# A change to a kernel

A Trainium2 kernel in raw Bass for eight cores. Each change is traced through the code before it is run; then its result is given, and at the end why.

## The inputs

From the reference program:

~~~python
kernel_name = 'mk_conv_preact_d2_conv_nchw96_61ad1a'
~~~

The reference program's inputs, by name, type and shape, before any split over the cores:

~~~text
x: float32 [2, 96, 96, 96]
L0_conv_W_in: float32 [96, 384]
L0_conv_b_in: float32 [384]
L0_conv_w_dw: float32 [192, 1, 3, 3]
L0_conv_b_dw: float32 [192]
L0_conv_A_log: float32 [768, 16]
L0_conv_Dp: float32 [768]
L0_conv_W_x: float32 [768, 38]
L0_conv_W_delta: float32 [6, 768]
L0_conv_b_delta: float32 [768]
L0_conv_ln_g: float32 [192]
L0_conv_ln_b: float32 [192]
L0_conv_W_out: float32 [192, 96]
L1_conv_xw: float32 [256, 96]
L1_conv_xb: float32 [256]
L1_conv_bcw: float32 [512, 96]
L1_conv_bcb: float32 [512]
L1_conv_dw: float32 [256, 96]
L1_conv_db: float32 [256]
L1_conv_yw: float32 [256, 256]
L1_conv_yb: float32 [256]
L1_conv_mw: float32 [256, 1024]
L1_conv_mb: float32 [256]
L1_conv_gw: float32 [256, 1024]
L1_conv_gb: float32 [256]
L1_conv_ow: float32 [96, 256]
L1_conv_ob: float32 [96]
~~~

## The kernel

This version passes the check below. Parts that the changes do not touch are left out, as marked.

~~~python
from contextlib import ExitStack
import concourse.bass as bass
from concourse import mybir
F32, F32R = mybir.dt.float32, mybir.dt.float32r
ALU = mybir.AluOpType
ACT = mybir.ActivationFunctionType
C, H, W = 96, 96, 96
L = H * W
D = 192
N = 16
EPS = 1e-5
BATCHES, CORES = 2, 8
QUARTERS = CORES // BATCHES
R4 = 4 * W
NR = L // R4
HH = H // 2
PW = W + 2
XR = 5
XB = (HH + 2) // XR
Z_EARLY = 3
SET_AT = {NR // 2 - 5: 0, NR // 2 - 2: 1}
T = 512
# ... lines 23 to 48 stand in the diff
DIRS = (0, 2, 1, 3)
SW = 2 * R4
NS = L // SW
HRING, CRING = 6, 2
LQ = L // QUARTERS
PIECES = 6
TM = LQ // PIECES
YRING = 3
K_ID, K_REV, K_GM, K_MEAN, K_EPS, K_ONE = 0, 128, 256, 256 + C, 384 + C, 385 + C
K_END = K_ONE + 1
ARENA = 48000
ENGINES = 5
def vmamba_then_s6(nc, x, win, wdw, wdv, v192, wxp, alog, dp, wdel, wout, w1, b1, yw, yb, wt, bm, ow, ob, const, inner,
                   pick, out):
    ctx = ExitStack()
    with ctx:
        def sb(name, shape):
            return ctx.enter_context(nc.sbuf_tensor(name, shape, F32))
        def sem(name):
            return ctx.enter_context(nc.semaphore(name))
        u_d = nc.dram_tensor("u_d", [D, L], F32).ap()
        bc_d = nc.dram_tensor("bc_d", [2, N, T], F32).ap()
        z_d = nc.dram_tensor("z_d", [D, L], F32).ap()
        yf_d = nc.dram_tensor("yf_d", [D, L], F32).ap()
        yb_d = nc.dram_tensor("yb_d", [D, L], F32).ap()
# ... lines 74 to 76 left out
        cst = sb("cst", [128, K_END])
        ident = cst[:, K_ID:K_ID + 128]
        flip = cst[:, K_REV:K_REV + 128]
# ... lines 80 to 84 left out
        wz = sb("wz", [C, D])
        wzs = sb("wzs", [C, D])
        bzs = sb("bzs", [128, 2])
        taps = sb("taps", [128, 2, 9])
        vec = sb("vec", [128, 8])
        wx = sb("wx", [128, 2, 3, XC])
        wdl = sb("wdl", [97, KT * 128])
        aneg = sb("aneg", [128, N * KT])
# ... lines 93 to 99 stand in the diff
        gn = sb("gn", [C, 8])
        b1t = sb("b1t", [128, 8])
        b1s = sb("b1s", [128, 8])
        nb1 = sb("nb1", [128, 2])
        zero = sb("zero", [128, 1])
        ybt = sb("ybt", [128, 2])
        bmt = sb("bmt", [128, 4])
        bmf = sb("bmf", [128, 4])
        owt = sb("owt", [128, 2, C])
        obt = sb("obt", [C, 1])
        arena = sb("arena", [128, ARENA])
        arena_at = nc.sbuf_base - 4 * ARENA
        def lay(at, sizes):
            out_ = []
            for n in sizes:
                out_.append(arena[:, at:at + n])
                at += n
            assert at <= ARENA, at
            return out_
# ... lines 119 to 131 left out
        (p_mf,) = lay(ARENA - 8 * 512, [8 * 512])
# ... lines 133 to 135 left out
        step = 6 * PW + 4
        at_rows = ARENA - 8 * 512 - 1904
        at_taps = at_rows + 4 * step
        x_rows_hi = [part_at(f"x_rows_hi_{q}", at_rows + q * step, [C + 1, 6, PW]) for q in range(2)]
# ... lines 140 to 160 stand in the diff
        o_rs = o_rs.rearrange("p (q t) -> p q t", q=2)
        o_sq = o_sq.rearrange("p (q j t) -> p q j t", q=2, j=2)
        o_n = o_n.rearrange("p (q j t) -> p q j t", q=N_RING, j=2)
        o_g, o_z = (v.rearrange("p (q j t) -> p q j t", q=q, j=2) for v, q in ((o_g, G_RING), (o_z, LATE_RING)))
        second, l_0 = lay(0, [2 * L, 2 * L])
# ... lines 166 to 183 left out
        m_g, m_p = (v.rearrange("p (j t) -> p j t", j=2) for v in lay(at_tail, [2 * TM, 2 * TM]))
        at_y_hi, at_y_lo = at_tail + 4 * TM, len(late) * PIECE
        y_hi, y_lo = ([part_at(f"y_{i}_{q}", at + q * 2 * PIECE, [128, 2 * NDIR, TM]) for q in range(2)]
                      for i, at in enumerate((at_y_hi, at_y_lo)))
        assert at_y_hi + 4 * PIECE <= ARENA and at_y_lo + 4 * PIECE <= at_first
        c_weights = l_w[:, 3 * LAT:4 * LAT]
        x_hi, x_lo = (part_at(f"x_{i}", at_first + i * PIECE, [C, NDIR, TM]) for i in range(2))
# ... lines 191 to 197 stand in the diff
        weights_in = sem("weights_in")
        merge_parts_in = [sem(f"merge_parts_in_{half}") for half in range(2)]
        norm_weights_in = sem("norm_weights_in")
        image_in = [sem(f"image_in_{half}") for half in range(2)]
# ... lines 202 to 236 left out
        u_in = [sem(f"u_in_{q}") for q in range(2)]
        u_reversed = sem("u_reversed")
# ... lines 239 to 270 stand in the diff
        post_z_in = [sem(f"post_z_in_{q}") for q in range(LATE_RING)]
        post_ways_sum = sem("post_ways_sum")
# ... lines 273 to 318 left out
        def barrier(eng, index):
            eng.drain().then_inc(phase_done, 1)
            eng.wait_ge(phase_done, ENGINES * (index + 1))
        def wait(eng, semaphore, count):
            if count > 0:
                eng.wait_ge(semaphore, count)
        def is_state(g):
            return 0 <= g < NCH * N
        def piece(step, table):
            for m in (step // N + 1, (step + LEAD) // N + 1):
# ... lines 329 to 339 stand in the diff
        def conv_rows(r):
            return p_xp[:, 4 * r:4 * r + 6, :]
        def backward(v, s):
            return v[:, ::-1][:, s * SW:(s + 1) * SW]
        def columns(v, i, width, back=False):
            at = bass.ds(W - width - i * width if back else i * width, width)
# ... lines 346 to 359 left out
        post = [*range(1, NCH - 1), 0, NCH - 1]
# ... lines 361 to 370 left out
        def _(sp):
# ... lines 372 to 403 left out
            def store_set(set_):
# ... lines 405 to 410 left out
                else:
                    for half in range(2):
                        sp.wait_ge(sets_silu, 3 + half)
                        rows = slice(half * HH // 2, (half + 1) * HH // 2)
# ... lines 415 to 433 left out
            for q in range(2):
                sp.wait_ge(z_stored[q], 32 * NCH // 2)
            barrier(sp, 0)
            def load_u(m):
                wait(sp, du_ready, KT * (m - 1))
                wait(sp, xdbl_psum, m - 1)
                u, fwd, bwd = uu[:, m % 2], bass.ds(m * T, T), bass.ds(L - T - m * T, T)
                for to, of in ((u[:, 0, :], u_d[0:128, fwd]), (u[0:64, 1, :], u_d[128:D, fwd]),
                               (u[:, 2, :], u_d[0:128, bwd]), (u[64:128, 3, :], u_d[128:D, bwd])):
                    sp.dma_start(to, of).then_inc(u_in[m % 2], 16)
            def store_b(m):
# ... lines 445 to 460 stand in the diff
            load_u(1)
            store_b(0)
            for c in range(NCH):
                for p in range(N // 2):
                    spread_b(c, p)
                    if p == 0 and c + 2 < NCH:
                        load_u(c + 2)
                if c + 1 < NCH:
# ... lines 469 to 471 left out
            def load_sums(c):
                at, q = bass.ds(post[c] * T, T), in_slot(c)
# ... lines 474 to 485 stand in the diff
            def load_later_sums(c):
                if c:
                    load_sums(c)
            def load_late(c):
                at, late = bass.ds(post[c] * T, T), c % LATE_RING
                wait(sp, post_gated, 2 * (c - LATE_RING + 1))
                sp.dma_start(o_z[:, late, 0, :], z_d[0:128, at]).then_inc(post_z_in[late], 16)
                sp.dma_start(o_z[0:64, late, 1, :], z_d[128:D, at]).then_inc(post_z_in[late], 16)
                sp.dma_start(xr[:, at], x[0, :, at]).then_inc(post_z_in[late], 16)
# ... lines 495 to 515 left out
        def _(pool):
            pool.memset(p_xp, 0.0).then_inc(pads_zeroed, 1)
            pool.wait_ge(taps_high, 1)
            pool.tensor_tensor(taps_lo, p_wa, taps_hi.bitcast(F32), ALU.subtract).then_inc(taps_split, 1)
            for r in range(NR // 2):
                pool.wait_ge(rows_high, r + 1)
                wait(pool, conv_psum, r - 1)
# ... lines 523 to 576 stand in the diff
                for j, n_ in halves:
                    pool.wait_ge(post_scaled, 2 * c + j + 1)
                    norm = o_n[0:n_, c % N_RING, j, :]
                    pool.tensor_tensor(norm, norm, o_z[0:n_, c % LATE_RING, j, :], ALU.mult).then_inc(post_gated, 1)
# ... lines 581 to 588 left out
            def gather(to, rows, column, arrived):
                numbers = bass.IndirectOffsetOnAxis(ap=picked[0:to.shape[0], column:column + 1], axis=0)
                pool.indirect_dma_start(to, None, rows, numbers).then_inc(arrived, 16)
# ... lines 592 to 612 left out
        def _(act):
# ... lines 614 to 630 left out
            def silu_set(set_):
                for half in range(2):
                    act.wait_ge(tap_added, set_ * 18 + 17 + half)
                    rows = p_ac[:, set_, half * HH // 2:(half + 1) * HH // 2, :]
# ... lines 635 to 651 left out
            for r2 in range(NR // 4):
                for q in range(2):
# ... lines 654 to 659 left out
                    act.activation(p_us[:, q, :], bank[q][:, 0:R4], ACT.Silu, bias=vec[:, 6:7]).then_inc(silu_done, 1)
                    if r2 * 2 + q in SET_AT:
                        silu_set(SET_AT[r2 * 2 + q])
            barrier(act, 0)
            def copy_xdbl(m):
# ... lines 665 to 758 stand in the diff
                for j, n_ in halves:
                    act.wait_ge(post_centred, 2 * c + j + 1)
                    act.activation(o_sq[0:n_, c % 2, j, :], o_g[0:n_, c % G_RING, j, :], ACT.Square).then_inc(post_square, 1)
            def one_over_deviation(c):
                act.wait_ge(post_var, c + 1)
                wait(act, post_norm, 2 * (c - 1))
                act.activation(o_rs[:, c % 2, :], bank[2 + c % 2][:, :], ACT.Ln, bias=eps).then_inc(post_ln, 1)
                act.wait_ge(post_ln, c + 1)
                act.activation(o_rs[:, c % 2, :], o_rs[:, c % 2, :], ACT.Exp, scale=-0.5).then_inc(post_rstd, 1)
            def scale_norm(c):
                wait(act, post_out, c - N_RING + 1)
                for j, n_ in halves:
                    act.wait_ge(post_norm, 2 * c + j + 1)
                    act.activation(o_n[0:n_, c % N_RING, j, :], o_g[0:n_, c % G_RING, j, :], ACT.Identity,
                                   bias=vec[0:n_, 4 + j:5 + j], scale=vec[0:n_, 2 + j:3 + j]).then_inc(post_scaled, 1)
# ... lines 774 to 779 left out
            def gates(ct, r):
                i, at = ct * NR + r, slice(r * R4, (r + 1) * R4)
# ... lines 782 to 835 left out
        def _(dve):
# ... lines 837 to 885 left out
            for set_ in range(2):
                dve.wait_ge(projection_copied, XB * (set_ + 1))
                for tap in range(9):
                    for half in range(2):
                        r0, n_ = half * HH // 2, HH // 2
                        rows = p_ac[:, set_, r0:r0 + n_, :]
                        moved = p_x2[:, set_, r0 + tap // 3:r0 + tap // 3 + n_, tap % 3:tap % 3 + W]
                        if tap == 0:
                            dve.tensor_scalar(rows, moved, taps[:, set_, 0:1], None, ALU.mult).then_inc(tap_added, 1)
                        else:
                            dve.wait_ge(tap_added, set_ * 18 + (tap - 1) * 2 + half + 1)
                            dve.scalar_tensor_tensor(rows, moved, taps[:, set_, tap:tap + 1], rows, ALU.mult, ALU.add) \
                                .then_inc(tap_added, 1)
            barrier(dve, 0)
            dve.memset(xd[64:96, :], 0.0)
# ... lines 901 to 979 stand in the diff
                for j, n_ in halves:
                    dve.wait_ge(post_ways_sum, 2 * c + j + 1)
                    dve.scalar_tensor_tensor(o_g[0:n_, c % G_RING, j, :], o_in[0:n_, in_slot(c), 0, j, :], dsum[0:n_, j:j + 1],
                                             o_in[0:n_, in_slot(c), 1, j, :], ALU.mult, ALU.add).then_inc(post_sum, 1)
            def centre(c):
                dve.wait_ge(post_mean, c + 1)
                for j, n_ in halves:
                    g = o_g[0:n_, c % G_RING, j, :]
                    dve.tensor_tensor(g, g, bank[c % 2][0:n_, :], ALU.subtract).then_inc(post_centred, 1)
# ... lines 989 to 1013 left out
            def inputs(ct, r):
                i, at = ct * NR + r, slice(r * R4, (r + 1) * R4)
# ... lines 1016 to 1024 left out
            def scan(ct, d, s):
                n, at = turn_of[ct, d, s], slice(s * SW, (s + 1) * SW)
                before = turn_of[ct, d, s - 1] if s else None
                wait(dve, l1_stored[n % HRING], 16 * (n // HRING))
                wait(dve, l1_scanned, max(n - 1, before + 1 if s else 0))
                start = l_h[:, before % HRING, SW - 1:SW] if s else zero[:, :]
                if d < 2:
                    dve.wait_ge(l1_v, ct * NR + 2 * (s + 1) if d == 0 else (ct + 1) * NR)
                    a, v = ((backward(w, s) if d else w[:, at]) for w in (l_a[ct], l_v[ct]))
                else:
                    c = copy_of[ct, d, s]
                    dve.wait_ge(l1_columns_copied, c + 1)
                    a, v = (l_cp[:, c % CRING, i, ::-1 if d == 3 else 1] for i in ((0, 1) if ct == 0 else (1, 0)))
                dve.tensor_tensor_scan(l_h[:, n % HRING, :], a, v, start, ALU.mult, ALU.add).then_inc(l1_scanned, 1)
# ... lines 1039 to 1101 left out
        def _(pe):
# ... lines 1103 to 1126 left out
            def project_z(c):
                pe.wait_ge(z_bias, 1)
                wait(pe, z_silu, 2 * (c - 1))
                at = slice(c * T, (c + 1) * T)
# ... lines 1131 to 1137 left out
            for i in range(2 * XB):
# ... lines 1139 to 1141 left out
                if i < XB:
                    for half in range(2):
                        at = half * HH + row
                        mm = pe.matmul(bank[2 + i % 2][64 * half:64 * half + 64, 0:XR * PW], p_wi[:, 128:D],
                                       p_xp[:, at:at + XR, :].rearrange("p h w -> p (h w)"), start=True, stop=True)
                else:
                    mm = pe.matmul(bank[2 + i % 2][:, 0:XR * PW], p_wi[:, 0:128],
                                   p_xp[:, HH + row:HH + row + XR, :].rearrange("p h w -> p (h w)"), start=True, stop=True)
                mm.then_inc(projection_psum, 1)
            pe.wait_ge(taps_split, 1)
            pe.wait_ge(merge_bias, 1)
            for r2 in range(NR // 4):
                for q in range(2):
# ... lines 1155 to 1159 left out
                    for tap in range(9):
                        hi, lo = taps_hi[:, tap, :], taps_lo[:, tap, :]
                        xh, xl = (v[q][:, tap // 3:tap // 3 + 4, tap % 3:tap % 3 + W] for v in (x_rows_hi, x_rows_lo))
                        for i, (w, x_) in enumerate(((hi, xh), (hi, xl), (lo, xh))):
# ... lines 1164 to 1267 stand in the diff
                pe.matmul(to, w[0], v[:, 0, :], start=True, stop=False)
                return pe.matmul(to, w[1], v[0:64, 1, :], start=False, stop=True)
            def mean(c):
                pe.wait_ge(post_sum, 2 * (c + 1))
                wait(pe, post_centred, 2 * (c - 1))
                over_channels(bank[c % 2][:, :], ones, o_g[:, c % G_RING]).then_inc(post_mean, 1)
            def variance(c):
                pe.wait_ge(post_square, 2 * (c + 1))
                wait(pe, post_ln, c - 1)
                over_channels(bank[2 + c % 2][:, :], ones, o_sq[:, c % 2]).then_inc(post_var, 1)
            def project_out(c):
                pe.wait_ge(post_gated, 2 * (c + 1))
                wait(pe, x1_ready, c - 1)
                over_channels(bank[4 + c % 2][0:C, :], w_out, o_n[:, c % N_RING]).then_inc(post_out, 1)
# ... lines 1282 to 1285 left out
            def gate_bias():
                for j in range(8):
                    mm = pe.matmul(WB[1][:, j:j + 1], l_w[:, j * 128:(j + 1) * 128], gn[:, 0:1], start=True, stop=True)
# ... lines 1289 to 1353 left out
    order = [g * D + c for g in range(4) for c in range(128)]
    order += [g * D + 128 + c for g in (0, 2, 1, 3) for c in range(64)]
    order = np.array(order)
# ... lines 1357 to 1405 left out
        for piece in range(PIECES):
# ... lines 1407 to 1419 left out
~~~

## The check

Each version is built for the chip and then run in the instruction-level simulator with its race detector on. The run must end, and the outputs must be finite and agree with the reference within bounds. A version can fail by a data race, a semaphore race, a deadlock, NaN or inf, wrong values, a read of memory that it has not written, or a refusal by the build. The simulator fills memory that was never written with NaN and refuses most reads of bytes that still belong to an earlier tile.

## Change 1, to the kernel above

~~~diff
--- before.py
+++ after.py
@@ -23,26 +23,23 @@
 TB = T // 128
 NCH = L // T
 KT = 4 * D // 128
-KD = 4
-ORDER = (4, 5, 0, 1, 2, 3)
+HALF = KT // 2
+PAIRS = KT // 2
 UC = 384
 DTR, B0, C0, XC = 6, 32, 64, 80
 LEAD = 7
-DELTA_AT = {-4: 0, -1: 1, 1: 2, 4: 3, 7: 4, 9: 5}
+DELTA_AT = {2 * k: k for k in range(KT)}
 def later(table, steps):
     return {at + steps: what for at, what in table.items()}
-XDBL_AT, TURN_BC_AT = {-6: 0}, {3: 0}
-ABS_EXP_AT, LOG_AT, REST_AT, DT_AT, DU_AT = (later(DELTA_AT, steps) for steps in (1, 2, 4, 5, 6))
-TURN_AT = {4: 0, 7: 1}
-LAST_AT = 2
-BACK_AT = {6: 0, 9: 1, 11: 2}
+XDBL_AT, TURN_C_AT = {-3: 0}, {-2: 0}
+ABS_EXP_AT, LOG_AT, FINISH_AT, DU_AT = (later(DELTA_AT, steps) for steps in (0, 1, 2, 3))
+Y_OUT_AT = 1
 STEPS = range(-N - LEAD - 1, (NCH + 1) * N)
-EXP_ORDER, SCAN_ORDER = (4, 0, 1, 5, 2, 3), (0, 1, 4, 2, 3, 5)
-EXP_DONE, SCAN_DONE = ({k: order.index(k) + 1 for k in range(KT)} for order in (EXP_ORDER, SCAN_ORDER))
 ADD, SUM, MEAN, CENTRE, SQUARE, VAR, RSTD, NORM, SCALE, GATE, OUT, RESIDUAL = 0, 0, 1, 2, 2, 3, 4, 5, 5, 6, 7, 8
 LATE = GATE - 2
 LAST_LAG = RESIDUAL
 IN_RING, N_RING, G_RING, LATE_RING = 3, 3, 8, 4
+SC_RING = 4
 LAT = 256
 NPASS = LAT // 128
 NDIR = 4
@@ -93,7 +90,7 @@
         dps = sb("dps", [128, 2, 4])
         dsum = sb("dsum", [128, 2])
         carry = sb("carry", [128, N, KT])
-        bct = sb("bct", [128, 2, TB, 2 * N])
+        cct = sb("cct", [128, 3, TB, N])
         wo = sb("wo", [128, 2, C])
         bnst = sb("bnst", [C, NCH * 6])
         mv = sb("mv", [C, 2])
@@ -140,21 +137,15 @@
         x_rows_lo = [part_at(f"x_rows_lo_{q}", at_rows + (2 + q) * step, [C + 1, 6, PW]) for q in range(2)]
         taps_hi, taps_lo = (part_at(f"taps_{i}", at_taps + i * 9 * 128, [C + 1, 9, 128]) for i in range(2))
         assert at_taps + 2 * 9 * 128 <= ARENA
-        (dt, du, dut, duT, dbu, dA, h, bb, dg, sc, yT, uu, xd, ee, ll, qq, ys) = lay(0, [
-            2 * KT * T, 2 * KD * T, 2 * T, 2 * TB * 256, 2 * KD * T, 2 * 2 * T, 2 * KT * T, 4 * T, 2 * T, 2 * UC, 2 * TB * UC,
-            2 * 4 * T, T, 2 * T, 2 * T, 2 * T, 3 * T])
-        dt = dt.rearrange("p (q k t) -> p q k t", q=2, k=KT)
-        du = du.rearrange("p (q k t) -> p q k t", q=2, k=KD)
-        dut = dut.rearrange("p (k t) -> p k t", k=2)
-        duT = duT.rearrange("p (q b d) -> p q b d", q=2, b=TB)
-        dbu = dbu.rearrange("p (q k t) -> p q k t", q=2, k=KD)
-        dA = dA.rearrange("p (q k t) -> p q k t", q=2, k=2)
-        h = h.rearrange("p (q k t) -> p q k t", q=2, k=KT)
+        (dt, du, dbu, h, bb, sc, ee, ww, ll, ys, uu, xd) = lay(0, [
+            2 * KT * T, 2 * KT * T, 2 * KT * T, 2 * KT * T, 4 * T, SC_RING * UC, 2 * T, 2 * T, 2 * T, PAIRS * T,
+            2 * 4 * T, T])
+        dt, du, dbu, h = (v.rearrange("p (q k t) -> p q k t", q=2, k=KT) for v in (dt, du, dbu, h))
         bb = bb.rearrange("p (q i t) -> p q i t", q=2, i=2)
-        dg, sc, ee, ll, qq = (v.rearrange("p (q t) -> p q t", q=2) for v in (dg, sc, ee, ll, qq))
-        yT = yT.rearrange("p (q b c) -> p q b c", q=2, b=TB)
+        sc = sc.rearrange("p (q c) -> p q c", q=SC_RING)
+        ee, ww, ll = (v.rearrange("p (q t) -> p q t", q=2) for v in (ee, ww, ll))
         uu = uu.rearrange("p (q j t) -> p q j t", q=2, j=4)
-        ys = ys.rearrange("p (k t) -> p k t", k=3)
+        ys = ys.rearrange("p (k t) -> p k t", k=PAIRS)
         (o_g, o_sq, o_rs, o_n, o_z, o_in) = lay(L, [
             G_RING * 2 * T, 4 * T, 2 * T, N_RING * 2 * T, LATE_RING * 2 * T, IN_RING * 6 * T])
         o_in = o_in.rearrange("p (q i j t) -> p q i j t", q=IN_RING, i=3, j=2)
@@ -191,7 +182,7 @@
         c_hi, c_lo = (part_at(f"c_{i}", at_first + 2 * PIECE + i * LAT, [C, LAT]) for i in range(2))
         assert 2 * PIECE + 2 * LAT <= WEIGHTS
         bank = [ctx.enter_context(nc.psum_tensor(f"bank{i}", [128, T], F32)) for i in range(8)]
-        P, DA, DB, Y, DELTA, TURN = bank[0:2], bank[2:4], bank[4], bank[5], bank[6], bank[7]
+        P, DA, Y, MIX = bank[0:2], bank[2:4], bank[4:7], bank[7]
         WB = bank[6:8]
         ZP = (bank[4:6], bank[6:8])
         phase_done = sem("phase_done")
@@ -239,32 +230,25 @@
         xdbl_psum = sem("xdbl_psum")
         xdbl_copied = sem("xdbl_copied")
         B_stored = sem("B_stored")
-        BC_turned_psum = sem("BC_turned_psum")
-        BC_turned = sem("BC_turned")
+        C_turned_psum = sem("C_turned_psum")
+        C_turned = sem("C_turned")
         delta_psum = sem("delta_psum")
         abs_done = sem("abs_done")
         exp_neg_done = sem("exp_neg_done")
+        one_plus_exp = sem("one_plus_exp")
         ln_done = sem("ln_done")
-        rounded_one_plus_exp = sem("rounded_one_plus_exp")
-        log_rest_ready = sem("log_rest_ready")
-        softplus_main = sem("softplus_main")
+        softplus_head = sem("softplus_head")
+        softplus_rest = sem("softplus_rest")
         dt_ready = sem("dt_ready")
         du_ready = sem("du_ready")
-        duT_psum = sem("duT_psum")
-        duT_ready = sem("duT_ready")
         B_spread = [sem(f"B_spread_{q}") for q in range(2)]
-        diag_ready = sem("diag_ready")
-        dBu_by_tensor = sem("dBu_by_tensor")
-        dBu_by_pool = sem("dBu_by_pool")
+        dBu_ready = sem("dBu_ready")
         decay_ready = sem("decay_ready")
         scanned = sem("scanned")
         carry_kept = sem("carry_kept")
         h_turned = sem("h_turned")
-        y_added_by_vector = sem("y_added_by_vector")
-        y_scaled_by_scalar = sem("y_scaled_by_scalar")
-        y_added_by_tensor = sem("y_added_by_tensor")
-        y_last_block_copied = sem("y_last_block_copied")
-        y_turned_back = sem("y_turned_back")
+        y_scaled = sem("y_scaled")
+        y_added = sem("y_added")
         y_copied = sem("y_copied")
         y_stored = sem("y_stored")
         post_in = [sem(f"post_in_{q}") for q in range(IN_RING)]
@@ -329,11 +313,11 @@
                 if 0 <= m < NCH and step - (m - 1) * N in table:
                     return m, table[step - (m - 1) * N]
             return None
-        def back(step):
-            c, n = step // N - 1, step % N
-            return (c, BACK_AT[n]) if 0 <= c < NCH and n in BACK_AT else None
         def delta_bank(m, i):
-            return DA[1] if m == 0 and i % 2 else DELTA
+            return DA[1] if m == 0 and i % 2 else MIX
+        def u_of(m, k):
+            u = uu[:, m % 2]
+            return u[:, 2, ::-1] if k in (2, 3) else u[:, k // 4, :]
         def z_with(r):
             rest = NCH - Z_EARLY
             return range(Z_EARLY + rest * r // (NR // 2), Z_EARLY + rest * (r + 1) // (NR // 2))
@@ -445,16 +429,16 @@
                 sp.wait_ge(xdbl_copied, m + 1)
                 sp.dma_start(bc_d[m % 2], xd[B0:B0 + N, :]).then_inc(B_stored, 16)
             def store_y(c):
-                fwd, bwd = bass.ds(c * T, T), bass.ds(L - T - c * T, T)
-                sp.wait_ge(y_copied, 3 * (c + 1))
-                sp.dma_start(yf_d[0:128, fwd], ys[:, 0, :]).then_inc(y_stored, 16)
-                sp.dma_start(yb_d[0:128, bwd], ys[:, 1, :]).then_inc(y_stored, 16)
-                sp.dma_start(yf_d[128:D, fwd], ys[0:64, 2, :]).then_inc(y_stored, 16)
-                sp.dma_start(yb_d[128:D, bwd], ys[64:128, 2, :]).then_inc(y_stored, 16)
+                at = bass.ds(c * T, T)
+                sp.wait_ge(y_copied, PAIRS * (c + 1))
+                sp.dma_start(yf_d[0:128, at], ys[:, 0, :]).then_inc(y_stored, 16)
+                sp.dma_start(yb_d[0:128, at], ys[:, 1, :]).then_inc(y_stored, 16)
+                sp.dma_start(yf_d[128:D, at], ys[0:64, 2, :]).then_inc(y_stored, 16)
+                sp.dma_start(yb_d[128:D, at], ys[64:128, 2, :]).then_inc(y_stored, 16)
             def spread_b(c, p):
                 pair = c * (N // 2) + p
                 sp.wait_ge(B_stored, 16 * (c + 1))
-                wait(sp, dBu_by_pool, 4 * (pair - 1))
+                wait(sp, dBu_ready, 4 * (pair - 1))
                 sp.dma_start(bb[:, pair % 2, :, :], bc_d[c % 2, p * 2:p * 2 + 2, :].unsqueeze(0).broadcast_to([128, 2, T])) \
                     .then_inc(B_spread[pair % 2], 16)
             load_u(0)
@@ -474,12 +458,13 @@
                 wait(sp, post_sum, 2 * (c - IN_RING + 1))
                 if post[c] in (0, NCH - 1):
                     sp.wait_ge(y_stored, 64 * NCH)
-                for i, of in enumerate((u_d, yf_d, yb_d)):
-                    sp.dma_start(o_in[:, q, i, 0, :], of[0:128, at]).then_inc(post_in[q], 16)
-                    sp.dma_start(o_in[0:64, q, i, 1, :], of[128:D, at]).then_inc(post_in[q], 16)
+                back = bass.ds(L - T - post[c] * T, T)
+                for i, (of, where) in enumerate(((u_d, at), (yf_d, at), (yb_d, back))):
+                    sp.dma_start(o_in[:, q, i, 0, :], of[0:128, where]).then_inc(post_in[q], 16)
+                    sp.dma_start(o_in[0:64, q, i, 1, :], of[128:D, where]).then_inc(post_in[q], 16)
             sp.wait_ge(y_stored, 64 * (NCH - 1))
             sp.wait_ge(du_ready, KT * NCH)
-            sp.wait_ge(BC_turned_psum, NCH)
+            sp.wait_ge(xdbl_psum, NCH)
             load_sums(0)
             store_y(NCH - 1)
             barrier(sp, 1)
@@ -523,54 +508,37 @@
                 pool.tensor_tensor(x_rows_lo[r % 2], conv_rows(r), x_rows_hi[r % 2].bitcast(F32), ALU.subtract) \
                     .then_inc(rows_split, 1)
             barrier(pool, 0)
-            def rest_of_log(m, i):
-                if m == 0:
-                    return
-                pool.wait_ge(rounded_one_plus_exp, KT * m + i + 1)
-                pool.tensor_tensor(qq[:, i % 2, :], ee[:, i % 2, :], qq[:, i % 2, :], ALU.subtract).then_inc(log_rest_ready, 1)
-            def finish_dt(m, i):
-                k, q = ORDER[i], m % 2
-                if m == 0:
-                    return
-                pool.wait_ge(log_rest_ready, KT * m + i + 1)
-                pool.wait_ge(softplus_main, KT * m + i + 1)
-                wait(pool, decay_ready, KT * N * (m - 1))
-                pool.tensor_tensor(dt[:, q, k, :], ll[:, i % 2, :], qq[:, i % 2, :], ALU.add).then_inc(dt_ready, 1)
             def times_u(m, i):
-                k, q = ORDER[i], m % 2
-                u = uu[:, q, 2, ::-1] if k in (2, 3) else uu[:, q, k // KD, :]
                 pool.wait_ge(dt_ready, KT * m + i + 1)
-                if k < KD:
-                    wait(pool, dBu_by_pool, 2 * N * (m - 1))
-                else:
-                    wait(pool, duT_psum, 2 * (m - 1) + k - KD + 1)
-                pool.tensor_tensor(du[:, q, k, :] if k < KD else dut[:, k - KD, :], dt[:, q, k, :], u,
-                                   ALU.mult).then_inc(du_ready, 1)
-            def state(c, n):
-                g, pair = c * N + n, c * (N // 2) + n // 2
-                pool.wait_ge(du_ready, KT * (c + 1))
+                wait(pool, dBu_ready, 2 * N * (m - 1))
+                pool.tensor_tensor(du[:, m % 2, i, :], dt[:, m % 2, i, :], u_of(m, i), ALU.mult).then_inc(du_ready, 1)
+            def keep_carry(g):
+                pool.wait_ge(scanned, KT * (g + 1))
+                pool.tensor_copy(carry[:, g % N, :], h[:, g % 2, :, T - 1]).then_inc(carry_kept, 1)
+            def state(g):
+                c, n = divmod(g, N)
+                pair = g // 2
                 if n % 2 == 0:
                     pool.wait_ge(B_spread[pair % 2], 16 * (pair // 2 + 1))
-                b = bb[:, pair % 2, n % 2, :].unsqueeze(1).broadcast_to([128, 2, T])
+                b = bb[:, pair % 2, n % 2, :].unsqueeze(1).broadcast_to([128, HALF, T])
                 for half in range(2):
-                    ks = slice(2 * half, 2 * half + 2)
-                    wait(pool, scanned, KT * (g - 2) + max(SCAN_DONE[2 * half], SCAN_DONE[2 * half + 1]))
-                    pool.tensor_tensor(dbu[:, g % 2, ks, :], du[:, c % 2, ks, :], b, ALU.mult).then_inc(dBu_by_pool, 1)
+                    ks = slice(half * HALF, (half + 1) * HALF)
+                    pool.wait_ge(du_ready, KT * c + (half + 1) * HALF)
+                    wait(pool, scanned, KT * (g - 2) + (half + 1) * HALF)
+                    pool.tensor_tensor(dbu[:, g % 2, ks, :], du[:, c % 2, ks, :], b, ALU.mult).then_inc(dBu_ready, 1)
             for step in STEPS:
-                if is_state(step):
-                    state(*divmod(step, N))
-                if made := piece(step, DT_AT):
-                    finish_dt(*made)
+                if is_state(step - 1):
+                    keep_carry(step - 1)
+                if is_state(step + 1):
+                    state(step + 1)
                 if made := piece(step, DU_AT):
                     times_u(*made)
-                if made := piece(step, REST_AT):
-                    rest_of_log(*made)
             barrier(pool, 1)
             def add_ways(c):
                 q = in_slot(c)
                 pool.wait_ge(post_in[q], 96 * (c // IN_RING + 1))
                 for j, n_ in halves:
-                    forward, backward_ = o_in[0:n_, q, 1, j, :], o_in[0:n_, q, 2, j, :]
+                    forward, backward_ = o_in[0:n_, q, 1, j, :], o_in[0:n_, q, 2, j, ::-1]
                     pool.tensor_tensor(forward, forward, backward_, ALU.add).then_inc(post_ways_sum, 1)
             def gate(c):
                 pool.wait_ge(post_z_in[c % LATE_RING], 48 * (c // LATE_RING + 1))
@@ -665,94 +633,81 @@
                 act.wait_ge(xdbl_psum, m + 1)
                 wait(act, delta_psum, KT * m)
                 wait(act, B_stored, 16 * m)
-                act.copy(xd[0:XC, :], TURN[0:XC, :]).then_inc(xdbl_copied, 1)
+                act.copy(xd[0:XC, :], MIX[0:XC, :]).then_inc(xdbl_copied, 1)
             def reverse_rest(m):
                 act.wait_ge(u_in[m % 2], 64 * (m // 2 + 1))
                 act.copy(uu[64:128, m % 2, 1, :], uu[64:128, m % 2, 3, ::-1]).then_inc(u_reversed, 1)
-            def copy_bc(m):
-                act.wait_ge(BC_turned_psum, m + 1)
-                wait(act, y_added_by_vector, 3 * N * (m - 1))
-                rows = TURN[:, 0:TB * C].rearrange("p (b i n) -> p b i n", b=TB, i=3)[:, :, B0 // 32:C0 // 32 + 1, 0:N]
-                act.copy(bct[:, m % 2, :, :].rearrange("p b (i n) -> p b i n", i=2), rows).then_inc(BC_turned, 1)
+            def copy_c(m):
+                act.wait_ge(C_turned_psum, m + 1)
+                wait(act, y_scaled, TB * N * (m - 2))
+                turned = MIX[:, 0:TB * C].rearrange("p (b n) -> p b n", b=TB)[:, :, C0:C0 + N]
+                act.copy(cct[:, m % 3, :, :], turned).then_inc(C_turned, 1)
             def abs_of_delta(m, i):
                 item = KT * m + i
                 act.wait_ge(delta_psum, item + 1)
-                wait(act, log_rest_ready, item - 1)
+                wait(act, softplus_head, item - 1)
                 act.activation(ee[:, i % 2, :], delta_bank(m, i)[:, :], ACT.Abs).then_inc(abs_done, 1)
             def exp_of_abs(m, i):
-                item = KT * m + i
-                act.wait_ge(abs_done, item + 1)
+                act.wait_ge(abs_done, KT * m + i + 1)
                 act.activation(ee[:, i % 2, :], ee[:, i % 2, :], ACT.Exp, scale=-1.0).then_inc(exp_neg_done, 1)
-            def log_of_exp(m, i):
+            def add_one(m, i):
                 item = KT * m + i
                 act.wait_ge(exp_neg_done, item + 1)
+                wait(act, softplus_rest, item - 1)
+                act.activation(ww[:, i % 2, :], ee[:, i % 2, :], ACT.Copy, bias=1.0).then_inc(one_plus_exp, 1)
+            def log_of_sum(m, i):
+                item = KT * m + i
+                act.wait_ge(one_plus_exp, item + 1)
                 wait(act, dt_ready, item - 1)
-                act.activation(ll[:, i % 2, :], ee[:, i % 2, :], ACT.Ln, bias=1.0).then_inc(ln_done, 1)
-            def copy_dut(m, i):
-                act.wait_ge(duT_psum, 2 * m + i + 1)
-                wait(act, dBu_by_tensor, 2 * N * (m - 1))
-                act.copy(duT[:, m % 2, :, i * 128:(i + 1) * 128], TURN[:, :].rearrange("p (b d) -> p b d", b=TB)) \
-                    .then_inc(duT_ready, 1)
-            def diagonal(g):
-                c, n = divmod(g, N)
-                act.wait_ge(BC_turned, c + 1)
-                wait(act, dBu_by_tensor, 2 * (g - 1))
-                for b in range(TB):
-                    made = act.activation(dg[:, g % 2, b * 128:(b + 1) * 128], ident, ACT.Copy, scale=bct[:, c % 2, b, n:n + 1])
-                made.then_inc(diag_ready, 1)
+                act.activation(ll[:, i % 2, :], ww[:, i % 2, :], ACT.Ln).then_inc(ln_done, 1)
             def decay(g, k):
                 c, n = divmod(g, N)
-                act.wait_ge(dt_ready, KT * (c + 1))
-                if k < KD:
-                    to = DA[k % 2][:, :]
-                    wait(act, scanned, KT * g + SCAN_DONE[k - 2] if k >= 2 else KT * (g - 1) + SCAN_DONE[k + 2])
-                else:
-                    to = dA[:, g % 2, k - KD, :]
-                    wait(act, scanned, KT * (g - 2) + SCAN_DONE[k])
-                act.activation(to, dt[:, c % 2, k, :], ACT.Exp, scale=aneg[:, n * KT + k:n * KT + k + 1]) \
+                act.wait_ge(dt_ready, KT * c + (KT if g == 0 else k + 1))
+                wait(act, scanned, KT * g + k - 1)
+                act.activation(DA[k % 2][:, :], dt[:, c % 2, k, :], ACT.Exp, scale=aneg[:, n * KT + k:n * KT + k + 1]) \
                     .then_inc(decay_ready, 1)
-            def scale_last_block(g):
+            def scale_block(g, b):
                 c, n = divmod(g, N)
-                act.wait_ge(h_turned, TB * (g + 1))
-                wait(act, y_added_by_tensor, g - 1)
-                act.activation(sc[:, g % 2, :], P[1][:, 0:UC], ACT.Copy, scale=bct[:, c % 2, TB - 1, N + n:N + n + 1]) \
-                    .then_inc(y_scaled_by_scalar, 1)
-            def copy_last_block(c):
-                act.wait_ge(y_added_by_tensor, N * (c + 1))
-                wait(act, y_turned_back, 3 * (c - 1))
-                act.copy(yT[:, c % 2, TB - 1, :], Y[:, 0:UC]).then_inc(y_last_block_copied, 1)
+                use = TB * g + b
+                if n == 0:
+                    act.wait_ge(C_turned, c + 1)
+                act.wait_ge(h_turned, use + 1)
+                wait(act, y_added, use - SC_RING + 1)
+                act.activation(sc[:, use % SC_RING, :], P[b % 2][:, 0:UC], ACT.Copy, scale=cct[:, c % 3, b, n:n + 1]) \
+                    .then_inc(y_scaled, 1)
+            def copy_y(c, pair):
+                act.wait_ge(y_added, TB * N * (c + 1))
+                wait(act, y_stored, 64 * c)
+                act.copy(ys[:, pair, :], Y[pair][:, :]).then_inc(y_copied, 1)
             act.preload_act_table_set("natural_log_exp_and_others")
             act.wait_ge(carry_zeroed, 1)
             for g in STEPS:
-                if is_state(g):
-                    decay(g, 2)
-                if made := piece(g, LOG_AT):
-                    log_of_exp(*made)
+                done = g // N - 1 if g % N == Y_OUT_AT and 0 < g // N <= NCH else None
+                for k in range(2, KT):
+                    if is_state(g):
+                        decay(g, k)
+                    if done is not None and k < 2 + PAIRS:
+                        copy_y(done, k - 2)
+                    if is_state(g - 1):
+                        scale_block(g - 1, k - 2)
+                if made := piece(g + 1, XDBL_AT):
+                    reverse_rest(made[0])
+                if made := piece(g - 1, XDBL_AT):
+                    copy_xdbl(made[0])
+                if made := piece(g - 1, TURN_C_AT):
+                    copy_c(made[0])
+                if is_state(g + 1):
+                    decay(g + 1, 0)
                 if made := piece(g, ABS_EXP_AT):
                     abs_of_delta(*made)
-                if is_state(g):
-                    decay(g, 3)
+                if made := piece(g, LOG_AT):
+                    add_one(*made)
+                if is_state(g + 1):
+                    decay(g + 1, 1)
                 if made := piece(g, ABS_EXP_AT):
                     exp_of_abs(*made)
-                if g % N == LAST_AT and 0 < g // N <= NCH:
-                    copy_last_block(g // N - 1)
-                if made := piece(g - 1, XDBL_AT):
-                    copy_xdbl(made[0])
-                if made := piece(g + 1, XDBL_AT):
-                    reverse_rest(made[0])
-                if made := piece(g - 1, TURN_BC_AT):
-                    copy_bc(made[0])
-                if made := piece(g - 1, TURN_AT):
-                    copy_dut(*made)
-                if is_state(g + 1):
-                    diagonal(g + 1)
-                    decay(g + 1, 4)
-                    decay(g + 1, 0)
-                if is_state(g - 1):
-                    scale_last_block(g - 1)
-                if is_state(g + 1):
-                    decay(g + 1, 1)
-                    decay(g + 1, 5)
+                if made := piece(g, LOG_AT):
+                    log_of_sum(*made)
             barrier(act, 1)
             def square(c):
                 wait(act, post_var, c - 1)
@@ -901,79 +856,47 @@
             dve.memset(xd[96:97, :], 1.0)
             dve.memset(carry[:, :, :], 0.0).then_inc(carry_zeroed, 1)
             dve.wait_ge(carry_zeroed, 1)
-            def round_one_plus_exp(m, i):
+            def head_of_softplus(m, i):
+                dve.wait_ge(exp_neg_done, KT * m + i + 1)
+                delta = delta_bank(m, i)[:, :]
+                dve.scalar_tensor_tensor(delta, delta, 0.0, ee[:, i % 2, :], ALU.max, ALU.add).then_inc(softplus_head, 1)
+            def rest_of_softplus(m, i):
                 item = KT * m + i
-                dve.wait_ge(exp_neg_done, item + 1)
-                wait(dve, dt_ready, item - 1)
-                dve.tensor_scalar(qq[:, i % 2, :], ee[:, i % 2, :], 1.0, -1.0, ALU.add, ALU.add) \
-                    .then_inc(rounded_one_plus_exp, 1)
-            def softplus(m, i):
+                dve.wait_ge(one_plus_exp, item + 1)
+                dve.wait_ge(softplus_head, item + 1)
+                delta = delta_bank(m, i)[:, :]
+                dve.scalar_tensor_tensor(delta, ww[:, i % 2, :], -1.0, delta, ALU.add, ALU.subtract).then_inc(softplus_rest, 1)
+            def finish_softplus(m, i):
                 item = KT * m + i
                 dve.wait_ge(ln_done, item + 1)
-                dve.scalar_tensor_tensor(ll[:, i % 2, :], delta_bank(m, i)[:, :], 0.0, ll[:, i % 2, :], ALU.max, ALU.add) \
-                    .then_inc(softplus_main, 1)
-            def finish_first_dt(i):
-                dve.wait_ge(rounded_one_plus_exp, i + 1)
-                dve.tensor_tensor(qq[:, i % 2, :], ee[:, i % 2, :], qq[:, i % 2, :], ALU.subtract).then_inc(log_rest_ready, 1)
-                dve.wait_ge(log_rest_ready, i + 1)
-                dve.wait_ge(softplus_main, i + 1)
-                dve.tensor_tensor(dt[:, 0, ORDER[i], :], ll[:, i % 2, :], qq[:, i % 2, :], ALU.add).then_inc(dt_ready, 1)
+                dve.wait_ge(softplus_rest, item + 1)
+                wait(dve, decay_ready, KT * N * (m - 1))
+                wait(dve, du_ready, KT * (m - 1))
+                dve.tensor_tensor(dt[:, m % 2, i, :], ll[:, i % 2, :], delta_bank(m, i)[:, :], ALU.subtract) \
+                    .then_inc(dt_ready, 1)
             def scan(g, k):
-                c, n = divmod(g, N)
-                dve.wait_ge(decay_ready, KT * g + EXP_DONE[k])
+                n = g % N
+                dve.wait_ge(decay_ready, KT * g + k + 1)
+                dve.wait_ge(dBu_ready, 2 * g + k // HALF + 1)
                 if k == 0:
                     wait(dve, h_turned, TB * (g - 1))
-                    wait(dve, carry_kept, g - N + 1)
-                if k < KD:
-                    dve.wait_ge(dBu_by_pool, 2 * g + k // 2 + 1)
-                    a, b = DA[k % 2][:, :], dbu[:, g % 2, k, :]
-                else:
-                    dve.wait_ge(dBu_by_tensor, 2 * g + k - KD + 1)
-                    a, b = dA[:, g % 2, k - KD, :], DB[:, :]
-                dve.tensor_tensor_scan(h[:, g % 2, k, :], a, b, carry[:, n, k:k + 1], ALU.mult, ALU.add).then_inc(scanned, 1)
-            def keep_carry(g):
-                dve.wait_ge(scanned, KT * (g + 1))
-                dve.tensor_copy(carry[:, g % N, :], h[:, g % 2, :, T - 1]).then_inc(carry_kept, 1)
-            def add_y(g, b):
-                c, n = divmod(g, N)
-                y, cc = yT[:, c % 2, b, :], bct[:, c % 2, b, N + n:N + n + 1]
-                dve.wait_ge(h_turned, TB * g + b + 1)
-                if n == 0:
-                    wait(dve, y_turned_back, 3 * (c - 1))
-                    dve.tensor_scalar(y, P[b % 2][:, 0:UC], cc, None, ALU.mult).then_inc(y_added_by_vector, 1)
-                else:
-                    dve.wait_ge(y_added_by_vector, 3 * (g - 1) + b + 1)
-                    dve.scalar_tensor_tensor(y, P[b % 2][:, 0:UC], cc, y, ALU.mult, ALU.add).then_inc(y_added_by_vector, 1)
-            def copy_y(c, unit):
-                dve.wait_ge(y_turned_back, 3 * c + unit + 1)
-                wait(dve, y_stored, 64 * c)
-                dve.tensor_copy(ys[:, unit, :], TURN[:, :]).then_inc(y_copied, 1)
+                    wait(dve, carry_kept, g - 1)
+                dve.tensor_tensor_scan(h[:, g % 2, k, :], DA[k % 2][:, :], dbu[:, g % 2, k, :], carry[:, n, k:k + 1],
+                                       ALU.mult, ALU.add).then_inc(scanned, 1)
             for g in STEPS:
                 if is_state(g):
                     scan(g, 0)
+                if made := piece(g, FINISH_AT):
+                    finish_softplus(*made)
+                if is_state(g):
                     scan(g, 1)
-                if is_state(g - 1):
-                    keep_carry(g - 1)
-                    add_y(g - 1, 0)
+                if made := piece(g, LOG_AT):
+                    head_of_softplus(*made)
                 if is_state(g):
-                    scan(g, 4)
-                if is_state(g - 1):
-                    add_y(g - 1, 1)
-                if is_state(g):
-                    scan(g, 2)
+                    for k in range(2, KT):
+                        scan(g, k)
                 if made := piece(g, LOG_AT):
-                    softplus(*made)
-                if is_state(g - 1):
-                    add_y(g - 1, 2)
-                if made := piece(g, LOG_AT):
-                    round_one_plus_exp(*made)
-                    if made[0] == 0:
-                        finish_first_dt(made[1])
-                if made := back(g - 1):
-                    copy_y(*made)
-                if is_state(g):
-                    scan(g, 3)
-                    scan(g, 5)
+                    rest_of_softplus(*made)
             barrier(dve, 1)
             def add_input(c):
                 wait(dve, post_scaled, 2 * (c - G_RING + 1))
@@ -1164,104 +1087,61 @@
                             mm = pe.matmul(bank[q][:, 0:R4], w, x_, start=(tap + i == 0), stop=(tap == 8 and i == 2))
                     mm.then_inc(conv_psum, 1)
             barrier(pe, 0)
-            freed = [(phase_done, ENGINES)]
-            def take_turn_bank(until):
-                pe.wait_ge(*freed[0])
-                freed[0] = until
             def xdbl(m):
-                take_turn_bank((xdbl_copied, m + 1))
+                wait(pe, dt_ready, KT * m)
                 pe.wait_ge(u_reversed, m + 1)
-                o, u = TURN[0:XC, :], uu[:, m % 2]
+                o, u = MIX[0:XC, :], uu[:, m % 2]
                 pe.matmul(o, wx[:, 0, 0, :], u[:, 0, :], start=True, stop=False)
                 pe.matmul(o, wx[:, 0, 1, :], u[:, 1, :], start=False, stop=False)
                 pe.matmul(o, wx[:, 0, 2, :], u[:, 2, ::-1], start=False, stop=True).then_inc(xdbl_psum, 1)
-            def turn_bc(m):
-                take_turn_bank((BC_turned, m + 1))
+            def turn_c(m):
+                pe.wait_ge(xdbl_copied, m + 1)
                 for b in range(TB):
-                    mm = pe.transpose(TURN[:, b * C:(b + 1) * C], xd[0:C, b * 128:(b + 1) * 128], cst[0:C, K_ID:K_ID + C])
-                mm.then_inc(BC_turned_psum, 1)
+                    mm = pe.transpose(MIX[:, b * C:(b + 1) * C], xd[0:C, b * 128:(b + 1) * 128], cst[0:C, K_ID:K_ID + C])
+                mm.then_inc(C_turned_psum, 1)
             def delta(m, i):
-                k = ORDER[i]
-                wait(pe, softplus_main, KT * m + i - (1 if m == 0 else 0))
-                pe.wait_ge(xdbl_copied, m + 1)
-                pe.matmul(delta_bank(m, i)[:, :], wdl[:, k * 128:(k + 1) * 128], xd[0:97, :], start=True, stop=True) \
+                pe.wait_ge(C_turned, m + 1)
+                wait(pe, dt_ready, KT * m + i - (1 if m == 0 else 0))
+                pe.matmul(delta_bank(m, i)[:, :], wdl[:, i * 128:(i + 1) * 128], xd[0:97, :], start=True, stop=True) \
                     .then_inc(delta_psum, 1)
-            def turn_du(m, i):
-                take_turn_bank((duT_ready, 2 * m + i + 1))
-                pe.wait_ge(du_ready, KT * m + i + 1)
-                for b in range(TB):
-                    mm = pe.transpose(TURN[:, b * 128:(b + 1) * 128], dut[:, i, b * 128:(b + 1) * 128], ident)
-                mm.then_inc(duT_psum, 1)
-            def times_b(g, i):
-                c = g // N
-                pe.wait_ge(diag_ready, g + 1)
-                pe.wait_ge(duT_ready, 2 * (c + 1))
-                wait(pe, scanned, KT * g + (SCAN_DONE[KD] if i else 0))
-                for b in range(TB):
-                    mm = pe.matmul(DB[:, b * 128:(b + 1) * 128], duT[:, c % 2, b, i * 128:(i + 1) * 128],
-                                   dg[:, g % 2, b * 128:(b + 1) * 128], start=True, stop=True)
-                mm.then_inc(dBu_by_tensor, 1)
+            def turn(to, of, first):
+                return pe.matmul(to, of, ident, start=first, stop=True, is_transpose=True, skip_group_check=True)
             def turn_h(g, b):
                 pe.wait_ge(scanned, KT * (g + 1))
-                if b == 1:
-                    wait(pe, y_scaled_by_scalar, g)
-                else:
-                    wait(pe, y_added_by_vector, (3 * g, 0, 3 * g + 1, 3 * g + 2)[b])
+                wait(pe, y_scaled, TB * g + b - 1)
                 at = slice(b * 128, (b + 1) * 128)
-                def add(col, k, first=False):
-                    return pe.matmul(P[b % 2][:, col:col + 128], h[:, g % 2, k, at], ident, start=first, stop=True,
-                                     is_transpose=True, skip_group_check=True)
-                add(0, 0, True)
-                add(0, 1)
-                add(128, 2)
-                add(128, 3)
-                add(256, 4)
-                add(256, 5).then_inc(h_turned, 1)
-            def add_last_block(g):
+                for k in range(KT):
+                    to = P[b % 2][:, k // 2 * 128:(k // 2 + 1) * 128]
+                    mm = turn(to, h[:, g % 2, k, at], k == 0)
+                mm.then_inc(h_turned, 1)
+            def add_block(g, b):
                 c, n = divmod(g, N)
-                pe.wait_ge(y_scaled_by_scalar, g + 1)
-                if n == 0:
-                    wait(pe, y_last_block_copied, c)
-                pe.matmul(Y[:, 0:UC], ident, sc[:, g % 2, :], start=(n == 0), stop=(n == N - 1)).then_inc(y_added_by_tensor, 1)
-            def turn_back_y(c, unit):
-                take_turn_bank((y_copied, 3 * c + unit + 1))
-                pe.wait_ge(y_last_block_copied, c + 1)
-                pe.wait_ge(y_added_by_vector, 3 * N * (c + 1))
-                for b in range(TB):
-                    y = yT[:, c % 2, b, unit * 128:(unit + 1) * 128]
-                    there, back_ = slice(b * 128, (b + 1) * 128), slice((TB - 1 - b) * 128, (TB - b) * 128)
-                    if unit == 0:
-                        mm = pe.matmul(TURN[:, there], y, ident, start=True, stop=True)
-                    elif unit == 1:
-                        mm = pe.matmul(TURN[:, back_], y, flip, start=True, stop=True)
-                    else:
-                        pe.matmul(TURN[0:64, there], y[:, 0:64], ident, start=True, stop=True)
-                        mm = pe.matmul(TURN[64:128, back_], y[:, 64:128], flip, start=True, stop=True)
-                mm.then_inc(y_turned_back, 1)
+                use = TB * g + b
+                pe.wait_ge(y_scaled, use + 1)
+                for pair in range(PAIRS):
+                    if n == 0 and b == 0:
+                        wait(pe, y_copied, PAIRS * (c - 1) + pair + 1 if c else 0)
+                    mm = turn(Y[pair][:, b * 128:(b + 1) * 128], sc[:, use % SC_RING, pair * 128:(pair + 1) * 128],
+                              n == 0 and b == 0)
+                mm.then_inc(y_added, 1)
             for g in STEPS:
                 if is_state(g - 1):
                     turn_h(g - 1, 0)
-                if is_state(g):
-                    times_b(g, 0)
+                    turn_h(g - 1, 1)
+                if is_state(g - 2):
+                    add_block(g - 2, 2)
+                    add_block(g - 2, 3)
                 if is_state(g - 1):
-                    turn_h(g - 1, 1)
                     turn_h(g - 1, 2)
-                if is_state(g):
-                    times_b(g, 1)
-                if is_state(g - 1):
+                    add_block(g - 1, 0)
                     turn_h(g - 1, 3)
-                if is_state(g - 2):
-                    add_last_block(g - 2)
-                if made := back(g):
-                    turn_back_y(*made)
+                    add_block(g - 1, 1)
                 if made := piece(g, XDBL_AT):
                     xdbl(made[0])
+                if made := piece(g, TURN_C_AT):
+                    turn_c(made[0])
                 if made := piece(g, DELTA_AT):
                     delta(*made)
-                if made := piece(g, TURN_AT):
-                    turn_du(*made)
-                if made := piece(g, TURN_BC_AT):
-                    turn_bc(made[0])
             barrier(pe, 1)
             ones, w_out = (mean192, mean192[0:64, :]), (wo[:, 0, :], wo[0:64, 1, :])
             def over_channels(to, w, v):
~~~

### Trace

1. Hunks, in order:
   - Constants: `HALF=3`, `PAIRS=3`, new step tables, `SC_RING=4`.
   - `bct` becomes `cct` with three slots.
   - The arena is re-laid: `dut, duT, dA, dg, yT, qq` go, `ww` comes, and `ys` moves between `ll` and `uu`.
   - Banks: `Y` is banks 4-6 and `MIX` is bank 7.
   - Semaphores are renamed, removed or added, `u_of` is added, and `delta_bank` is revised.
   - SP: `store_y` stores backward sums in scan order, `load_sums` reads them at `back`, and the wait before `load_sums(0)` becomes `xdbl_psum`.
   - Pool: all of dBu, `du` and the carry; `add_ways` reverses its second operand.
   - ACT: softplus pieces, all decays into `DA`, all block scalings, `copy_y`.
   - DVE: scans and three softplus steps.
   - PE: `turn_c`, `turn_h`, and `add_block` by accumulating transposes.

2. Tables. For m, step offsets run from -7 to 15 relative to (m-1)*16. Keys are: xdbl -3, turn_c -2, delta 0..10, log 1..11, finish 2..12, du 3..13. All are reachable. For m=0 the last finish is step -4 and the last du is step -3. `state(0)` is issued at Pool step -1 and decay(0,0) at ACT step -1, so the prologue closes.

3. MIX. The chain is xdbl(m) after `dt_ready` 6m, copy after `xdbl_psum`, `turn_c` after `xdbl_copied`, `copy_c`, then delta after `C_turned`. `delta(m,i)` waits `dt_ready` 6m+i, so the previous item is finished. For m=0 it waits i-1, and the two alternating banks cover that. Decay(0,1) writes `DA[1]` only after `dt_ready` 6. No overlap.

4. Softplus values. Head is max(d,0)+e, rest is (w-1)-head, and finish is ln(w)-rest = max(d,0)+ln(w)+(e-(w-1)). This matches the removed formula. Each DVE instruction has one PSUM tensor input and fp32 output, which the Trainium skill's PSUM page permits. Overwriting `ee` and `ww` is covered: delta of item j implies `dt_ready` for item j-2, which implies its logarithm ended.

5. Decays and scans. ACT issues k=0,1 one step ahead, then 2..5, so `decay_ready` is monotone in k. Decay waits `scanned` 6g+k-1, which frees the bank used two scans before. At k=0 it is 6g-1, scan(g-1,4). Scan k waits 2g+k//3+1 dBu increments, matching Pool's two halves. `carry_kept` g-1 covers both the carry of g-16 and Pool's read of `h` slot g-2. `h_turned` 4(g-1) covers the PE read. These close.

6. Could PE and ACT lock? At step g, PE runs turns 0 and 1, adds (g-2,2) and (g-2,3), turn 2, add (g-1,0), turn 3, add (g-1,1). Turn 2 needs scale 0, and turn 3 needs scale 1. ACT's scale of use u needs `y_added` u-3, which is add u-4; for (g-1,3) that is (g-2,3), already earlier in PE order. At g=17, `copy_y(0,0)` needs 64 adds: the last is (15,3), issued at PE step 17 before add (16,0), which waits for the copies. `copy_y` 2 precedes scale 2 on ACT and needs no add of the new chunk. No cycle.

7. Does `start` wipe sums in `Y`? It is set only at n==0, b==0 for each bank. Blocks 1-3 then find clear bits and overwrite; n=1 onward adds. The skill's PSUM page limits the non-accumulating transpose to 1- and 2-byte elements; these are fp32. In `P`, only k==0 starts, and the pairs add in columns 0, 128 and 256. Closes.

8. Rings. `copy_c(m)` waits `y_scaled` 64(m-2), so chunk m-3 is done with slot m%3. `dt` waits 96(m-1) decays and 6(m-1) `du_ready`. `du` waits 32(m-1) dBu. The `bb` refill waits 4(pair-1). All close.

9. Direction. k=0..3 use directions 0..3, and `u_of` reverses for 2 and 3; k=4 and 5 use row set 1, whose upper half is reversed. `yb_d` holds scan order, and `back` = L-T-post*T plus `::-1` restores position. post 1..16 need backward chunks 16..1, stored under `y_stored` 64*17; 0 and 17 wait for 64*18.

10. Arena overlap of old and next phase, in floats per partition. `dt` 0-6144, `du` to 12288, `dbu` to 18432, `h` to 24576, `bb` to 26624, `sc` to 28160, `ee` to 29184, `ww` to 30208, `ll` to 31232, `ys` 31232-32768, `uu` to 36864, `xd` to 37376. Next phase from L=9216: `o_g` to 17408, `o_sq` 19456, `o_rs` 20480, `o_n` 23552, `o_z` 27648, then `o_in` slots 27648-30720, 30720-33792 and 33792-36864.

11. `load_sums(0)` runs before the barrier. `in_slot` is not printed; slot 2 is the one compatible with the removed layout, where the others hit `yT`. In the new layout slot 2 lies wholly in `uu`. `du_ready` 108 and `xdbl_psum` 18 retire all reads of `uu`. That early load closes.

12. What about `ys` and slot 1? Slot 1 contains all of 31232-32768. In the old layout `ys` began at 40192, outside `o_in`. `store_y(NCH - 1)` issues four DMAs that read `ys`, and then `barrier(sp, 1)` follows. The barrier's `eng.drain()` is an engine drain and counts `phase_done`; the wait on those DMAs would be `y_stored` 1152, which does not appear there.

13. Of the first loads after the barrier, c=1 and c=2 fill the other two slots. Their wait is `wait(sp, post_sum, 2 * (c - IN_RING + 1))`: -2 and 0, both skipped. `post[1]`=2 and `post[2]`=3 are not in `(0, NCH - 1)`, so `y_stored` is not waited there. The first load to use slot 1 writes `u_d[128:D]` over 31232-31744, which is `ys[0:64, 0, :]`, and its `yf_d` loads cover `ys[:, 1, :]` and `ys[0:64, 2, :]`.

14. Does the queue order the store's read before that write? The skill's DMA page says data is known to have landed only by the completion semaphore, and that nothing orders DMAs across the 16 engines. A store of 128 rows puts 8 partitions on an engine; a 64-row load puts 4 on each, so one partition can be on different engines. The lines between the barrier and the later loads are partly left out, so a hidden wait cannot be excluded, but no printed wait supplies it.

15. The main pipeline holds in every count tried. The one open access is DMA against DMA on `ys` after the second barrier: the last stores read bytes that the refill of `o_in` slot 1 writes, with no printed semaphore between. The forecast is a data race there; the remaining doubt is whether left-out lines or the simulator's treatment of one queue orders the pair.

Verdict before the run: it fails with a data race (chance of passing: 42 in 100).

### Result

The version failed with a data race.

~~~text
RaceCondition: Single-core race (core 0)
WRITE(arena) without proper synchronization with prior op READ(arena) that updates y_stored to 1104, but this WRITE only waited on y_stored >= 1088. Both are SDMA packets (numbered per (queue, engine) ring, over the whole run, in the order their producers registered them): prior is packets on HWDGE queue of SP (qSPDynamicHW) engines 0,1,2,3,4,5,6,7,8,9,10,11,12,13,14,15 (#392 on engine 0); current is packets on HWDGE queue of SP (qSPDynamicHW) engines 0,1,2,3,4,5,6,7,8,9,10,11,12,13,14,15 (#397 on engine 0): the two DMAs spray these bytes over their engines differently (or the simulator does n [cut]
Prior Instruction I-860 :  SP DMACopy wait:S[y_copied]>=54 out=[dt.float32@yf_d_set+8704:[[9216, 128], [1, 512]]] in=[dt.float32@arena_set+31232:[[48000, 128], [1, 512]]] queue=qSPDynamicHW mode=Copy oob_is_err=True cce_op=AluOpType.bypass single_packet=False ant_dge_precooked=True  update:S[y_stored]+=16
Current Instruction I-867 :  SP DMACopy out=[dt.float32@arena_set+31232:[[48000, 64], [1, 512]]] in=[dt.float32@u_d_set+1180672:[[9216, 64], [1, 512]]] queue=qSPDynamicHW mode=Copy oob_is_err=True cce_op=AluOpType.bypass single_packet=False ant_dge_precooked=False  update:S[post_in_1]+=16
~~~

## Trying a fix

Steps 12 and 13 found this fault: the prior READ is the first DMA of `store_y(NCH - 1)`, raising `y_stored` to 1104; the WRITE at arena 31232 is `load_sums(1)`, ordered only after 1088. Waiting for 1152 on every load with `c > 0` covers all four stores.

~~~diff
--- before.py
+++ after.py
@@ -457,5 +457,5 @@
                 at, q = bass.ds(post[c] * T, T), in_slot(c)
                 wait(sp, post_sum, 2 * (c - IN_RING + 1))
-                if post[c] in (0, NCH - 1):
+                if c:
                     sp.wait_ge(y_stored, 64 * NCH)
                 back = bass.ds(L - T - post[c] * T, T)
~~~

The four last stores bring `y_stored` to 64 * 18 = 1152 and are issued on SP before `load_sums(1)`, so the wait must end. `load_sums(0)` keeps its wait of 1088 and uses the slot over `uu`. Loads of positions 0 and 17 keep their wait, since their `c` is 16 and 17. The arena total is unchanged. What remains is a later fault in the post phase or wrong values that the race hid; the reversal arithmetic closes on recount. Chance of passing: 88 in 100.

The patched version passed the check.

The run confirms that the patched version passes, with the 1152 wait ahead of the `c` = 1 load; it was not run on a chip. The patch cures the fault and leaves the change's schedule and arena intact. It gives up the overlap of that load, and of whatever SP issues after it, with the last stores. That `load_sums(0)` uses the slot over `uu` rests on the left-out `in_slot`. No second place to mend shows.

## Why change 1 failed

The deciding rule is from the Trainium skill's DMA page: only the completion semaphore shows that a DMA is done, and nothing orders the 16 engines. Within one ring, that is one queue of one engine, a later write does come after an earlier read. The message does not grant that order here: it says that the two DMAs spread these bytes over their engines differently, or names an alternative whose text is cut. Before the change the layout protected these lines: `ys` began at 40192, past the end of `o_in` at 36864, so no load of sums could reach it. Where the two DMAs put the same bytes on different engines, a chip could store overwritten sums too; not run.

The trace in hindsight. The forecast was right, and for the right cause. Steps 12 and 13 decided it, on the layout added up in step 10.

Step 11 inferred slot 2 for the first load because `in_slot` is left out; `post_in_1` for `c` = 1 agrees with step 13's slot 1. Step 14 left open a hidden wait and the ordering by one queue. The message closes both: the wait stood at 1088, and the pair is reported although both DMAs are on SP's queue. Steps 2 to 9 are consistent with the patched version's pass, since the patch leaves that schedule alone.

To carry over. When a change re-lays an arena that two phases share, add up where each buffer still being read by an in-flight DMA lands against the next phase's first loads. An engine barrier does not stand in for the completion semaphore of a DMA on SP's queue; without it, a later DMA's write is ordered after the read where both are on the same ring.
